# A change to a kernel

A Trainium2 kernel in raw Bass. Each change is traced through the code before it is run; then its result is given, and at the end why.

## The inputs

The reference program's inputs, by name, type and shape:

~~~text
x: float32 [128, 64, 128]
adj: float32 [64, 64]
L0_gnn_W1: float32 [128, 128]
L0_gnn_b1: float32 [128]
L0_gnn_W2: float32 [128, 128]
L0_gnn_b2: float32 [128]
L0_ffn_Wg: float32 [128, 8]
L0_ffn_bg: float32 [8]
L0_ffn_W1: float32 [8, 128, 512]
L0_ffn_b1: float32 [8, 512]
L0_ffn_W2: float32 [8, 512, 128]
L0_ffn_b2: float32 [8, 128]
L1_gnn_Wg0: float32 [128, 128]
L1_gnn_bg0: float32 [128]
L1_gnn_Wg1: float32 [128, 128]
L1_gnn_bg1: float32 [128]
L1_gnn_Wih: float32 [4, 512, 128]
L1_gnn_Whh: float32 [4, 512, 128]
L1_gnn_bih: float32 [4, 512]
L1_gnn_bhh: float32 [4, 512]
L1_ffn_W1: float32 [128, 512]
L1_ffn_b1: float32 [512]
L1_ffn_Wg: float32 [512, 8]
L1_ffn_bg: float32 [8]
L1_ffn_Wd: float32 [8, 512, 128]
L1_ffn_bd: float32 [8, 128]
~~~

## The kernel

This version passes the check below. Parts that the changes do not touch are left out, as marked.

~~~python
from contextlib import ExitStack
import concourse.bass as bass
from concourse import mybir
F32 = mybir.dt.float32
I32 = mybir.dt.int32
BF16 = mybir.dt.bfloat16
ALU = mybir.AluOpType
ACT = mybir.ActivationFunctionType
AX = mybir.AxisListType
ds = bass.ds
P = 128
N = 64
D = 128
B = 128
TILES = B * N // P
GT = 4
GROUPS = TILES // GT
GC = GT * P
HID = 512
C = HID // P
E = 8
EPS = 1e-5
SKIPS = 4
GATES = 4
FETCHES = GT
SLOT_TILE = 2 * P
SLOTS0 = (2 * B * N + E * (SLOT_TILE - 1)) // SLOT_TILE * SLOT_TILE
# ... lines 28 to 33 stand in the diff
SECT = 64
PASSES = 3
LEAVES = (0, 10, 20, 27, HALF)
RANGE, MARGIN = 2.002, 1e-3
REACH = 3e-7
CLOSE = 3e-5
SEED = 1597463007.0
AHEAD = 8
TINY = 1e-30
NUDGE = 1e-15
HUGE = 1e12
STRETCH = 4.0
# ... lines 46 to 51 stand in the diff
    def __init__(self, eng, sem):
        self.eng, self.sem, self.n = eng, sem, 0
    def __call__(self, ins):
        ins.then_inc(self.sem, 1)
        self.n += 1
        self.eng.wait_ge(self.sem, self.n)
    def put(self, ins):
        ins.then_inc(self.sem, 1)
        self.n += 1
        return self.n
    def need(self, n):
        if n:
            self.eng.wait_ge(self.sem, n)
    def reset(self):
        if self.n:
            self.eng.wait_ge(self.sem, self.n)
            self.eng.sem_inc(self.sem, -self.n)
        self.n = 0
def sweep(eng, step, last=GROUPS):
    for g in range(3):
        step(g, g % 2, g // 2)
    turns = (last - 4) // 2
    with eng.Fori(0, turns) as i:
        step(i * 2 + 3, 1, i + 1)
        step(i * 2 + 4, 0, i + 2)
    for g in range(2 * turns + 3, last + 1):
        step(g, g % 2, g // 2)
# ... lines 79 to 81 left out
def spectrum(nc, k, sem, A, loads, x_tok):
    with ExitStack() as own:
        def sb(name, shape, dtype=F32):
            return own.enter_context(nc.sbuf_tensor("h_" + name, shape, dtype))
# ... lines 86 to 107 left out
        diag2, coup2, need = sb("diag2", [P, HALF]), sb("coup2", [P, HALF]), sb("need", [P, N])
        step_t, trial, met, ratio, alike = (
            sb(n, [P, SECT]) for n in ("step_t", "trial", "met", "ratio", "alike"))
        order, fold, least, nlo, nwidth, hits, where = (
# ... lines 112 to 120 left out
        ps, ident, ones, BDU, BDUT, BDAT = k.ps, k.ident, k.ones, k.BDU, k.BDUT, k.BDAT
# ... lines 122 to 131 left out
        ch, s_load = k.ch, k.s_load
        block = own.enter_context(nc.Block())
        @block.sync
        def _(sp):
            for h in range(2):
                sp.dma_start(A[:, h * N:(h + 1) * N], loads["adj"]).then_inc(s_adj, 16)
            for q in range(4):
                r = slice(q * TILES // 4, (q + 1) * TILES // 4)
                sp.dma_start(k.X[:, r, :], x_tok[:, r, :]).then_inc(s_x, 16)
            for dst, src in loads["rows"](rows, rows2):
                sp.dma_start(dst, src).then_inc(s_rows, 16)
            for dst, src in loads["raw"](raw):
                sp.dma_start(dst, src).then_inc(s_raw, 16)
            sp.wait_ge(s_const, CONSTS)
            for dst, src in loads["rest"]:
                sp.dma_start(dst, src).then_inc(s_load, 16)
            sp.wait_ge(s_load, 16 * len(loads["rest"]))
        @block.gpsimd
        def _(pool):
            pool.memset(ident[:, :], 0.0).then_inc(s_pool, 1)
            pool.memset(pivot[:, :], 0.0).then_inc(s_pool, 1)
# ... lines 153 to 161 stand in the diff
            pool.affine_select(out=ident[:, :], in_=ident[:, :], compare_op=ALU.not_equal, fill=1.0, base=0,
                               pattern=[[-1, P]], channel_multiplier=1).then_inc(s_pool, 1)
            pool.memset(pivot[:, N:N + 1], 1.0).then_inc(s_const, 1)
            pool.wait_ge(s_const, CONSTS - 1)
            pool.affine_select(out=k.upper[:, :], in_=k.upper[:, :], compare_op=ALU.is_ge, fill=1.0, base=0,
                               pattern=[[-1, P]], channel_multiplier=1).then_inc(s_const, 1)
# ... lines 168 to 171 left out
            for n, (away, value) in enumerate(((0, 0.5), (1, -0.5), (1 - P, 0.5))):
                pool.wait_ge(s_pool, 4 + n)
                pool.affine_select(out=k.jump[:, :], in_=k.jump[:, :], compare_op=ALU.not_equal, fill=value, base=away,
                                   pattern=[[-1, P]], channel_multiplier=1).then_inc(s_pool, 1)
# ... lines 176 to 213 left out
        def _(act):
# ... lines 215 to 249 left out
            for n in range(2 * SKIPS):
                act.wait_ge(s_turn, n + 1)
                dst = (k.w_ihT, k.w_hhT)[n // SKIPS]
# ... lines 253 to 662 left out
        last = dve.bn_stats(k.st6[:, ds(g * GT + j, 1), :].rearrange("p a s -> p (a s)"),
                            k.X[:, ds(g * GT + j, 1), :].rearrange("p a d -> p (a d)"))
# ... lines 665 to 671 left out
    link(dve.scalar_tensor_tensor(out=k.va[:, :], in0=k.va[:, :], scalar=0.25, in1=k.vb[:, :],
                                  op0=ALU.mult, op1=ALU.add))
# ... lines 674 to 687 left out
        last = dve.tensor_scalar(k.ZB[u][:, j * P:(j + 1) * P],
                                 k.X[:, ds(g * GT + j, 1), :].rearrange("p a d -> p (a d)"),
                                 k.mean[:, ds(g * GT + j, 1)], k.rstd[:, ds(g * GT + j, 1)],
                                 ALU.subtract, ALU.mult)
    last.then_inc(s_z, 1)
def group_of(buf, g):
    return buf[:, ds(g * GT, GT), :]
# ... lines 695 to 698 left out
def layer_gnn0(nc, k, sem):
    s_stats, mixed, h_ready, dn_done, o_ready, back_done, added = (
        sem("a_" + n) for n in "stats mixed h dn o back added".split())
    MIX, DN, BACK = k.ps[0:2], k.ps[2:4], k.ps[4:6]
# ... lines 703 to 705 left out
        block = own.enter_context(nc.Block())
# ... lines 707 to 726 left out
        def _(act):
            for g in range(GROUPS):
                u = g % 2
                act.wait_ge(mixed, g + 1)
                if g >= 2:
                    act.wait_ge(dn_done, g - 1)
                act.activation(HT[u][:, :], MIX[u][:, :], ACT.Relu, bias=k.b_g0up[:, :]).then_inc(h_ready, 1)
# ... lines 734 to 759 left out
    link(dve.tensor_reduce(out=m, in_=scores, axis=AX.X, op=ALU.max))
# ... lines 761 to 763 left out
    link(dve.tensor_reduce(out=top, in_=t, axis=AX.X, op=ALU.max))
    link(dve.tensor_tensor(out, t, top[:, :, None].to_broadcast([P, tiles, E]), ALU.is_equal))
def rows_of_tiles(dram):
    return dram.rearrange("(t p) d -> p t d", p=P)
def keep_normalized(sp, k, z, z_ready, kept):
    zt = rows_of_tiles(z)
    def step(g, u, r):
        if isinstance(g, int) and g == GROUPS:
            return
        sp.wait_ge(z_ready, g + 1)
        sp.dma_start(group_of(zt, g), k.ZB[u][:, :].rearrange("p (t d) -> p t d", d=D)).then_inc(kept[u], 16)
    sweep(sp, step)
    for u in range(2):
        sp.wait_ge(kept[u], 16 * GROUPS // 2)
def gate0(nc, k, sem, z):
    s_std, s_std_done = sem("b_std"), sem("b_std_done")
    z_ready, turned, turned_sb, logits, logits_sb, s_ex, s_exd = (
        sem("b_z"), sem("b_turned"), sem("b_turned_sb"), sem("b_logits"), sem("b_logits_sb"),
        sem("b_ex"), sem("b_exd"))
    kept = [sem(f"b_kept{u}") for u in range(2)]
    TR, GA = [k.ps[0], k.ps[1]], [k.ps[2], k.ps[3]]
    with ExitStack() as own:
        m1 = own.enter_context(nc.sbuf_tensor("b_m1", [P, TILES], F32))
        m2 = own.enter_context(nc.sbuf_tensor("b_m2", [P, TILES], F32))
        ex = own.enter_context(nc.sbuf_tensor("b_ex", [P, TILES], F32))
        tm = own.enter_context(nc.sbuf_tensor("b_tm", [P, TILES, E], F32))
        block = own.enter_context(nc.Block())
        @block.sync
        def _(sp):
            keep_normalized(sp, k, z, z_ready, kept)
        @block.vector
        def _(dve):
# ... lines 796 to 799 left out
            def step(g, u, r):
                first = isinstance(g, int) and g == 0
                v, before = 1 - u, r - 1 + u
                if not (isinstance(g, int) and g >= GROUPS - 1):
                    if not first:
                        dve.wait_ge(turned, g)
                        dve.wait_ge(kept[v], before * 16 + 16)
                    normalize(dve, k, g + 1, v, z_ready)
                if not first:
                    dve.wait_ge(logits, g)
                    dve.tensor_tensor(group_of(k.LG, g - 1),
                                      GA[v][:, 0:GT * E].rearrange("p (t e) -> p t e", e=E),
                                      k.b_gate0[:, None, :].to_broadcast([P, GT, E]), ALU.add).then_inc(logits_sb, 1)
# ... lines 813 to 825 left out
        def _(act):
            norm_root(act, k, s_std, s_std_done)
            def step(g, u, r):
                if isinstance(g, int) and g == GROUPS:
                    return
                act.wait_ge(turned, g + 1)
                if not (isinstance(g, int) and g < 2):
                    act.wait_ge(logits, g - 1)
                act.activation(k.ZS[u][:, :], TR[u][:, :], ACT.Copy).then_inc(turned_sb, 1)
            sweep(act, step)
            act.wait_ge(s_ex, 1)
            act.activation(ex[:, :], m2[:, :], ACT.Exp).then_inc(s_exd, 1)
        @block.tensor
        def _(pe):
            def step(g, u, r):
                first, end = isinstance(g, int) and g == 0, isinstance(g, int) and g == GROUPS
                v = 1 - u
                if not end:
                    pe.wait_ge(z_ready, g + 1)
                    if not (isinstance(g, int) and g < 2):
                        pe.wait_ge(turned_sb, g - 1)
                    for j in range(GT):
                        c = slice(j * P, (j + 1) * P)
                        last = pe.transpose(TR[u][:, c], k.ZB[u][:, c], k.ident[:, :])
                    last.then_inc(turned, 1)
                if not first:
                    pe.wait_ge(turned_sb, g)
                    if not (isinstance(g, int) and g < 3):
                        pe.wait_ge(logits_sb, g - 2)
                    for j in range(GT):
                        last = pe.matmul(GA[v][:, j * E:(j + 1) * E], k.ZS[v][:, j * P:(j + 1) * P],
                                         k.w_gate0[:, :], start=True, stop=True)
# ... lines 858 to 865 stand in the diff
        H = [own.enter_context(nc.sbuf_tensor(f"j_H{u}", [P, C, GC], F32)) for u in range(2)]
        sc = own.enter_context(nc.sbuf_tensor("j_sc", [P, GC], F32))
        sel = own.enter_context(nc.sbuf_tensor("j_sel", [P, E], F32))
        m = own.enter_context(nc.sbuf_tensor("j_m", [P, TILES], F32))
        tm = own.enter_context(nc.sbuf_tensor("j_tm", [P, TILES, E], F32))
# ... lines 871 to 877 stand in the diff
            norm_scale(dve, k, link, s_std, s_std_done)
            link(dve.tensor_reduce(out=sel[:, :], in_=k.ident[:, :].rearrange("p (c q) -> p q c", c=C)[:, 0:E, :],
                                   axis=AX.X, op=ALU.add))
            link.reset()
            normalize(dve, k, 0, 0, z_ready)
            def step(g, u, r):
                first = isinstance(g, int) and g == 0
                v, before = 1 - u, r - 1 + u
                if not first:
                    dve.wait_ge(scores, g)
                    if not (isinstance(g, int) and g < 2):
                        dve.wait_ge(logits, g - 1)
                    dve.tensor_copy(sc[:, :], SC[:, :]).then_inc(scores_sb, 1)
                if not (isinstance(g, int) and g >= GROUPS - 1):
                    if not first:
                        dve.wait_ge(turned, g)
                        dve.wait_ge(kept[v], before * 16 + 16)
                    normalize(dve, k, g + 1, v, z_ready)
                if not first:
                    dve.wait_ge(logits, g)
                    dve.tensor_tensor(group_of(k.LG, g - 1), GA[:, 0:GT * E].rearrange("p (t e) -> p t e", e=E),
                                      k.b_gate1[:, None, :].to_broadcast([P, GT, E]), ALU.add).then_inc(logits_sb, 1)
            sweep(dve, step)
            dve.wait_ge(logits_sb, GROUPS)
            pick_first(dve, link, k, k.LG[:, :, :], TILES, k.K1[:, :, :], m[:, :], tm[:, :, :])
            dve.tensor_tensor(k.LG[:, :, :], k.LG[:, :, :], m[:, :, None].to_broadcast([P, TILES, E]),
                              ALU.subtract).then_inc(s_ex, 1)
            dve.wait_ge(s_exd, 1)
# ... lines 906 to 909 left out
        def _(act):
            norm_root(act, k, s_std, s_std_done)
            def step(g, u, r):
                if isinstance(g, int) and g == GROUPS:
                    return
                act.wait_ge(turned, g + 1)
                if not (isinstance(g, int) and g < 2):
                    act.wait_ge(up, (g - 1) * C)
                act.activation(k.ZS[u][:, :], TR[u][:, :], ACT.Copy).then_inc(turned_sb, 1)
                for c in range(C):
                    act.wait_ge(up, g * C + (c + 1))
                    if c == 0 and not (isinstance(g, int) and g < 2):
                        act.wait_ge(scores, g - 1)
                    act.activation(H[u][:, c, :], UP[c][:, :], ACT.Gelu, bias=k.b_up1[:, c:c + 1]).then_inc(gelu, 1)
            sweep(act, step)
            act.wait_ge(s_ex, 1)
            act.activation(tm[:, :, :], k.LG[:, :, :], ACT.Exp).then_inc(s_exd, 1)
        @block.tensor
        def _(pe):
            def step(g, u, r):
                first, end = isinstance(g, int) and g == 0, isinstance(g, int) and g == GROUPS
                v = 1 - u
                if not end:
                    pe.wait_ge(z_ready, g + 1)
                    if not (isinstance(g, int) and g < 2):
                        pe.wait_ge(turned_sb, g - 1)
# ... lines 936 to 938 left out
                    last.then_inc(turned, 1)
                if not first:
                    pe.wait_ge(gelu, g * C)
                    if not (isinstance(g, int) and g < 2):
                        pe.wait_ge(scores_sb, g - 1)
# ... lines 944 to 946 left out
                    last.then_inc(scores, 1)
                if not end:
                    pe.wait_ge(turned_sb, g + 1)
                    for c in range(C):
                        pe.matmul(UP[c][:, :], k.w_up1[:, c * P:(c + 1) * P], k.ZS[u][:, :],
                                  start=True, stop=True).then_inc(up, 1)
                if not first:
                    pe.wait_ge(scores_sb, g)
                    if not (isinstance(g, int) and g < 2):
                        pe.wait_ge(logits_sb, g - 1)
                    for j in range(GT):
                        last = pe.matmul(GA[:, j * E:(j + 1) * E], sc[:, j * P:(j + 1) * P], sel[:, :],
# ... lines 959 to 972 stand in the diff
            return own.enter_context(nc.sbuf_tensor(f"{tag}_{name}", shape, dtype))
        M, tot, S, slot, prod = (mine(x, [P, E, TILES]) for x in ("M", "tot", "S", "slot", "prod"))
        ones = mine("ones", [P, E * TILES])
        cnt, nb, end, off = (mine(x, [P, E]) for x in ("cnt", "nb", "end", "off"))
        fill, steps = mine("fill", [P, E, most]), mine("steps", [P, most])
        te, ef = mine("te", [1, tiles, E]), mine("ef", [1, tiles])
        pos = mine("pos", [P, TILES])
        part = mine("part", [P, TILES], I32)
        before_lo = [mine(f"before_lo{c}", [P, TILES]) for c in range(n)]
        hi = [mine(f"hi{c}", [P, TILES]) for c in range(n)]
        above = [mine(f"above{b}", [P, P]) for b in range(DEEP)]
        summed = mine("summed", [P, cols_])
# ... lines 985 to 990 stand in the diff
            def by_expert(buf):
                return buf[:, :, :].rearrange("p t e -> p e t")
            link(dve.memset(zero[:, :], 0.0))
            if n == 2:
                dve.tensor_tensor(M[:, :, :], by_expert(choices[0]), by_expert(choices[1]), ALU.add).then_inc(marks, 1)
            else:
                dve.tensor_copy(M[:, :, :], by_expert(choices[0])).then_inc(marks, 1)
            link(dve.memset(ones[:, :], 1.0))
            link(dve.tensor_scalar(steps[:, :], k.irow[:, 0:most], float(block), None, ALU.mult))
# ... lines 1000 to 1031 left out
            link(dve.tensor_scalar(ef[:, :], ef[:, :], float(E - 1), None, ALU.min))
            link(dve.tensor_copy(k.expert[:, 0:tiles], ef[:, :]))
            link.reset()
            dve.sem_inc(placed, 1)
            dve.sem_inc(oh_used, DEEP)
            with dve.Fori(0, TILES * n // DEEP) as i:
                for b in range(DEEP):
                    t, c = i * (DEEP // n) + b // n, b % n
                    dve.wait_ge(oh_used, i * DEEP + (b + 1))
                    dve.tensor_scalar(ohh[b][:, :], k.irow[:, 0:cols_], hi[c][:, ds(t, 1)], k.token[:, ds(t, 1)],
                                      ALU.is_equal, ALU.mult).then_inc(oh_ready, 1)
# ... lines 1043 to 1049 stand in the diff
            act.wait_ge(placed, 1)
            with act.Fori(0, TILES * n // DEEP) as i:
                for b in range(DEEP):
                    t, c = i * (DEEP // n) + b // n, b % n
                    act.wait_ge(oh_used, i * DEEP + (b + 1))
                    act.activation(above[b][:, :], k.irow[:, 0:P], ACT.Sign,
                                   bias=before_lo[c][:, ds(t, 1)]).then_inc(ab_ready, 1)
        @program.tensor
        def _(pe):
            pe.wait_ge(marks, 1)
            pe.matmul(RANK[:, :], k.upper[:, :], M[:, :, :].rearrange("p e t -> p (e t)"), start=True, stop=True)
            pe.matmul(TOT[:, :], k.ones[:, :], M[:, :, :].rearrange("p e t -> p (e t)"),
                      start=True, stop=True).then_inc(counted, 1)
            pe.matmul(LIST[:, 0:cols_], k.ident[:, :], zero[:, :], start=True, stop=False)
            with pe.Fori(0, TILES * n // DEEP) as i:
                for b in range(DEEP):
                    pe.wait_ge(oh_ready, i * DEEP + (b + 1))
                    pe.wait_ge(ab_ready, i * DEEP + (b + 1))
                    pe.matmul(LIST[:, 0:cols_], above[b][:, :], ohh[b][:, :], start=False, stop=False).then_inc(oh_used, 1)
            pe.matmul(LIST[:, 0:cols_], k.ident[:, :], zero[:, :], start=False, stop=True).then_inc(listed, 1)
            pe.wait_ge(s_kept, 1)
            pe.matmul(SEATS[:, 0:cols_], k.jump[:, :], summed[:, :], start=True, stop=True).then_inc(listed, 1)
def experts(nc, k, sem, tag, z, y, slots, w_up_all, w_up, w_dn, b_up, b_dn):
    w_ready, turned, turned_sb, up, gelu, dn, y_ready, copied = (
        sem(f"{tag}_{n}") for n in "w turned turned_sb up gelu dn y copied".split())
    fetched, stored = ([sem(f"{tag}_{n}{u}") for u in range(2)] for n in ("fetched", "stored"))
    TR, UP, Y = k.ps[0:2], [k.ps[2:4], k.ps[4:6]], k.ps[6:8]
    NT, HALVES = slots // SLOT_TILE, SLOT_TILE // P
    yt = rows_of_tiles(y)
    with ExitStack() as own:
        def mine(name, shape, dtype=F32):
            return [own.enter_context(nc.sbuf_tensor(f"{tag}_{name}{u}", shape, dtype)) for u in range(2)]
        idx = [mine(f"idx{h}_", [P, 1], I32) for h in range(HALVES)]
        Z, ZT, ys = mine("Z", [P, HALVES, P]), mine("ZT", [P, SLOT_TILE]), mine("ys", [P, HALVES, D])
        H = mine("H", [P, C, SLOT_TILE])
        w1, b1 = mine("w1", [P, HID]), mine("b1", [P, C])
        block = own.enter_context(nc.Block())
        @block.gpsimd
        def _(pool):
            def step(t, u, r):
                if isinstance(t, int) and t == NT:
                    return
                if not (isinstance(t, int) and t < 2):
                    pool.wait_ge(turned, t - 1)
                for h in range(HALVES):
                    pool.tensor_copy(idx[h][u][:, :], k.sitter[:, ds(t * HALVES + h, 1)]).then_inc(copied, 1)
                pool.wait_ge(copied, HALVES)
                pool.sem_inc(copied, -HALVES)
                for h in range(HALVES):
                    pool.indirect_dma_start(Z[u][:, h, :], None, z,
                                            bass.IndirectOffsetOnAxis(ap=idx[h][u][:, 0:1], axis=0)
                                            ).then_inc(fetched[u], 16)
            sweep(pool, step, NT)
        @block.vector
        def _(dve):
# ... lines 1105 to 1111 left out
            def step(t, u, r):
# ... lines 1113 to 1118 left out
                if not first:
                    v, before = 1 - u, r - 1 + u
                    b2 = b_dn[:, :, :].rearrange("p e d -> p (e d)")
                    kinds = 1 if w_up is not None else HALVES
                    es = [dve.value_load(k.expert[0:1, ds(t * kinds + (h - kinds), 1)], min_val=0, max_val=E - 1)
# ... lines 1124 to 1135 left out
        def _(act):
            def turn_out(t, u):
                act.wait_ge(turned, t + 1)
                act.activation(ZT[u][:, :], TR[u][:, 0:SLOT_TILE], ACT.Copy).then_inc(turned_sb, 1)
            def step(t, u, r):
                if isinstance(t, int) and t == NT:
                    return
                if isinstance(t, int) and t == 0:
                    turn_out(0, 0)
                for c in range(C):
                    if c % 2 == 0:
                        act.wait_ge(up, t * C + (c + 2))
                    if c == 0 and not (isinstance(t, int) and t < 2):
                        act.wait_ge(dn, t - 1)
                    act.activation(H[u][:, c, :], UP[u][c // 2][:, c % 2 * SLOT_TILE:(c % 2 + 1) * SLOT_TILE],
                                   ACT.Gelu, bias=(b1[u] if w_up is not None else b_up)[:, c:c + 1]).then_inc(gelu, 1)
                if not (isinstance(t, int) and t == NT - 1):
                    turn_out(t + 1, 1 - u)
            sweep(act, step, NT)
        @block.tensor
        def _(pe):
            def turn(t, u, r):
                pe.wait_ge(fetched[u], (r + 1) * (16 * HALVES))
                if not (isinstance(t, int) and t < 2):
                    pe.wait_ge(turned_sb, t - 1)
                for h in range(HALVES):
                    last = pe.transpose(TR[u][:, h * P:(h + 1) * P], Z[u][:, h, :], k.ident[:, :])
                last.then_inc(turned, 1)
            def step(t, u, r):
# ... lines 1165 to 1168 left out
                if not end:
                    pe.wait_ge(turned_sb, t + 1)
                    if w_up is not None:
                        pe.wait_ge(w_ready, t + 1)
                    if not (isinstance(t, int) and t < 2):
                        pe.wait_ge(gelu, (t - 1) * C)
                    for c in range(C):
                        pe.matmul(UP[u][c // 2][:, c % 2 * SLOT_TILE:(c % 2 + 1) * SLOT_TILE],
                                  (w1[u] if w_up is not None else w_up_all)[:, c * P:(c + 1) * P], ZT[u][:, :],
                                  start=True, stop=True).then_inc(up, 1)
                if not (isinstance(t, int) and t >= NT - 1):
                    turn(t + 1, v, r + u)
                if not first:
                    kinds = 1 if w_up is not None else HALVES
                    es = [pe.value_load(k.expert[0:1, ds(t * kinds + (h - kinds), 1)], min_val=0, max_val=E - 1)
                          for h in range(kinds)]
                    pe.wait_ge(gelu, t * C)
                    if not (isinstance(t, int) and t < 3):
                        pe.wait_ge(y_ready, t - 2)
                    w2 = w_dn[:, :, :, :].rearrange("p e c d -> p (e c d)")
                    for h in range(HALVES):
                        for c in range(C):
                            last = pe.matmul(Y[v][:, h * D:(h + 1) * D], H[v][:, c, h * P:(h + 1) * P],
                                             w2[:, ds(es[h % kinds] * (C * D) + c * D, D)], start=(c == 0), stop=(c == C - 1))
                    last.then_inc(dn, 1)
            sweep(pe, step, NT)
        @block.sync
        def _(sp):
            def step(t, u, r):
                if isinstance(t, int) and t == NT:
                    return
                sp.wait_ge(y_ready, t + 1)
                sp.dma_start(yt[:, ds(t * HALVES, HALVES), :], ys[u][:, :, :]).then_inc(stored[u], 16)
# ... lines 1202 to 1244 stand in the diff
    link(dve.tensor_scalar(out.bitcast(I32), bits.bitcast(I32), -1.0, SEED, ALU.mult, ALU.add))
    for _ in range(3):
        link(dve.tensor_tensor(t, out, half, ALU.mult))
        link(dve.tensor_tensor(t, t, out, ALU.mult))
        link(dve.scalar_tensor_tensor(out=out, in0=t, scalar=1.5, in1=out, op0=ALU.add, op1=ALU.mult))
def gnn1(nc, k, sem, y):
    (scaled, z_ready, mixed, mixed_sb, up, h_ready, dn, o_ready, mix2, h2, used, fed, gated, cell, tanh_c, hid) = (
        sem("d_" + n) for n in
        "scaled z mixed mixed_sb up h dn o mix2 h2 used fed gated cell tanhc hid".split())
    fetched = [sem(f"d_fetched{b}") for b in range(AHEAD)]
    MIX, UP, DN, MIX2, GATE = [k.ps[0], k.ps[7]], k.ps[1], k.ps[2], k.ps[3], k.ps[4:7]
    USED = [0, 2, 3]
    with ExitStack() as own:
        def pair(name):
            return [own.enter_context(nc.sbuf_tensor(f"d_{name}{u}", [P, GC], F32)) for u in range(2)]
        Y = [[own.enter_context(nc.sbuf_tensor(f"d_Y{b}{f}", [P, D], F32)) for f in range(2)] for b in range(AHEAD)]
# ... lines 1261 to 1263 left out
        block = own.enter_context(nc.Block())
        @block.gpsimd
        def _(pool):
            for n in range(TILES):
                b = n % AHEAD
                if n >= AHEAD:
                    pool.wait_ge(used, n + 1 - AHEAD)
                for f in range(2):
                    pool.indirect_dma_start(Y[b][f][:, :], None, y,
                                            bass.IndirectOffsetOnAxis(ap=k.seat[f][:, n:n + 1], axis=0)
                                            ).then_inc(fetched[b], 16)
# ... lines 1275 to 1338 left out
        def _(act):
            def normalized(g):
# ... lines 1341 to 1344 left out
                for j in range(GT):
                    n = g * GT + j
                    last = act.activation(k.ZB[u][:, j * P:(j + 1) * P], k.X[:, n, :], ACT.Identity,
                                          bias=k.mean[:, n:n + 1], scale=k.rstd[:, n:n + 1])
                last.then_inc(z_ready, 1)
            def gate(g):
# ... lines 1351 to 1354 left out
                for n, j in enumerate(USED):
                    last = act.activation(gates[j][u][:, :], GATE[n][:, :], ACT.Tanh if j == 2 else ACT.Sigmoid,
                                          bias=k.b_lstm[:, j:j + 1])
# ... lines 1358 to 1425 left out
    wide, lanes = {2: (4, B), 3: (7, B // 2), 4: (4, B)}[n_skip]
    return wide, lanes, nw // wide * (B // lanes)
def lstm(nc, k, sem):
    fed, gated, cell, tanh_c, hid = sem("e_fed"), sem("e_gated"), sem("e_cell"), sem("e_tanhc"), sem("e_hid")
    with ExitStack() as own:
# ... lines 1431 to 1435 left out
        block = own.enter_context(nc.Block())
# ... lines 1437 to 1450 left out
        def _(pe):
            for p, wide, lanes, pairs, base in plan():
                with pe.Fori(0, pairs) as i:
                    for s in range(p):
                        for u in range(2):
                            n = i * (2 * p) + (base + 2 * s + u)
                            pe.wait_ge(gated, n + 1)
                            used = [0, 2, 3] if s == 0 else [0, 1, 2, 3]
# ... lines 1459 to 1471 left out
        def _(act):
            act.sem_inc(gated, 2)
            for p, wide, lanes, pairs, base in plan():
                with act.Fori(0, pairs) as i:
                    for s in range(p):
                        for u in range(2):
# ... lines 1478 to 1480 left out
                            for j in ([0, 2, 3] if s == 0 else [0, 1, 2, 3]):
                                w = (p - 1) * GATES + j
                                last = act.activation(gates[j][u][:, 0:wide * lanes], k.ps[4 * u + j][:, 0:wide * lanes],
                                                      ACT.Tanh if j == 2 else ACT.Sigmoid,
                                                      bias=k.b_lstm[:, w:w + 1])
# ... lines 1486 to 1518 left out
def add_back(nc, k, sem):
    copied, turned, added, s_stats = sem("f_copied"), sem("f_turned"), sem("f_added"), sem("f_stats")
    with nc.Block() as block:
        @block.scalar
        def _(act):
            def step(g, u, r):
                if isinstance(g, int) and g == GROUPS:
                    return
                if not (isinstance(g, int) and g < 2):
                    act.wait_ge(turned, g - 1)
                act.activation(k.ZS[u][:, :].rearrange("h (b t) -> h b t", t=N),
                               sequences(k.BIG, g).rearrange("h t b -> h b t"), ACT.Copy).then_inc(copied, 1)
            sweep(act, step)
        @block.tensor
        def _(pe):
            def step(g, u, r):
                if isinstance(g, int) and g == GROUPS:
                    return
                pe.wait_ge(copied, g + 1)
                if not (isinstance(g, int) and g < 2):
                    pe.wait_ge(added, g - 1)
                for j in range(GT):
                    c = slice(j * P, (j + 1) * P)
                    last = pe.transpose(k.ps[u][:, c], k.ZS[u][:, c], k.ident[:, :])
                last.then_inc(turned, 1)
            sweep(pe, step)
        @block.vector
        def _(dve):
            def step(g, u, r):
                if isinstance(g, int) and g == GROUPS:
                    return
                dve.wait_ge(turned, g + 1)
                dve.tensor_tensor(group_of(k.X, g), group_of(k.X, g),
                                  k.ps[u][:, :].rearrange("p (t d) -> p t d", d=D), ALU.add).then_inc(added, 1)
                if not (isinstance(g, int) and g < 1):
                    dve.wait_ge(added, g)
                    token_stats(dve, k, g - 1, s_stats)
            sweep(dve, step)
            dve.wait_ge(added, GROUPS)
            token_stats(dve, k, GROUPS - 1, s_stats)
            dve.wait_ge(s_stats, GROUPS)
# ... lines 1560 to 1566 stand in the diff
        def sem(name):
            return ctx.enter_context(nc.semaphore(name))
        ps = [ctx.enter_context(nc.psum_tensor(f"ps{i}", [P, GC], F32)) for i in range(8)]
        X = sb("X", [P, TILES, D])
        BIG = sb("BIG", [P, B * N])
        k = Shared()
        k.ps, k.X, k.BIG = ps, X, BIG
        k.w_g0 = sb("w_g0", [P, 2, D])
        k.w_g1 = sb("w_g1", [P, 2, D])
# ... lines 1576 to 1578 left out
        k.w_up1 = sb("w_up1", [P, HID])
        k.w_gate1 = sb("w_gate1", [P, C, P // C])
        k.w_dn1 = sb("w_dn1", [P, E, C, D])
# ... lines 1582 to 1586 left out
        k.b_up1 = k.bias_cols[:, SKIPS * GATES + E * C:BIAS_ROWS - 1]
# ... lines 1588 to 1594 left out
        k.b_dn1 = sb("b_dn1", [P, E, D])
        k.ident = sb("ident", [P, P])
# ... lines 1597 to 1601 left out
        k.ga, k.gb, k.gm, k.gs = (sb(n, [P, GT]) for n in ("ga", "gb", "gm", "gs"))
        k.irow = sb("irow", [P, IROW])
        k.token = sb("token", [P, TILES])
        k.upper = sb("upper", [P, P])
        k.jump = sb("jump", [P, P])
# ... lines 1607 to 1612 stand in the diff
        k.expert = sb("expert", [1, max(SLOTS0 // SLOT_TILE, SLOTS1 // P)], I32)
        k.st6 = sb("st6", [P, TILES, 6])
        k.mean, k.rstd, k.va, k.vb = (sb(n, [P, TILES]) for n in ("mean", "rstd", "va", "vb"))
        k.ZB = [sb(f"ZB{u}", [P, GC]) for u in range(2)]
        k.ZS = [sb(f"ZS{u}", [P, GC]) for u in range(2)]
        A = sb("A", [N, P])
        k.s_load, k.ch = sem("s_load"), sem("ch")
        def everywhere(v):
            return v.rearrange("(o d) -> o d", o=1).to_broadcast([P, v.shape[0]])
# ... lines 1622 to 1633 left out
        def rows_of(rows, rows2):
            n = SKIPS * GATES
            return [(rows[0:n, :], bih.rearrange("s (j q) -> (s j) q", q=P)),
                    (rows2[:, :], bhh.rearrange("s (j q) -> (s j) q", q=P)),
                    (rows[n:n + E * C, :], f0_b1.rearrange("e (c q) -> (e c) q", q=P)),
                    (rows[n + E * C:BIAS_ROWS - 1, :], f1_b1.rearrange("(c q) -> c q", q=P)),
# ... lines 1640 to 1642 left out
                    for u, w in enumerate((Wih, Whh)) for s in range(SKIPS)]
        early = []
        def early_sem(name):
            early.append(nc.alloc_semaphore(name=name))
            return early[-1]
# ... lines 1648 to 1656 stand in the diff
        experts(nc, k, sem, "c", z0, y0, SLOTS0, None, k.w_up0, k.w_dn0, k.b_up0, k.b_dn0)
        gnn1(nc, k, sem, y0)
# ... lines 1659 to 1667 stand in the diff
        'L1_ffn_bd']
_OUTS = [((128, 64, 128), 'float32')]
def kernel(**inputs):
    import numpy as _np
    import concourse.bacc as _bacc
# ... lines 1673 to 1680 left out
    for i, (shape, dtype) in enumerate(_OUTS):
# ... lines 1682 to 1686 left out
~~~

## The check

Each version is built for the chip and then run in the instruction-level simulator with its race detector on. The run must end, and the outputs must be finite and agree with the reference within bounds. A version can fail by a data race, a semaphore race, a deadlock, NaN or inf, wrong values, a read of memory that it has not written, or a refusal by the build. The simulator fills memory that was never written with NaN and refuses most reads of bytes that still belong to an earlier tile.

## Change 1, to the kernel above

~~~diff
--- before.py
+++ after.py
@@ -28,6 +28,8 @@
 SLOTS1 = -(-((B * N + E * (P - 1)) // P * P) // SLOT_TILE) * SLOT_TILE
 CONSTS = 11 + E
 IROW = max(SLOTS0 // P, P)
+ROW = 2 * D + 1
+NOWHERE = float(1 << 20)
 BIAS_ROWS = SKIPS * GATES + E * C + C + 1
 STEPS = N - 2
 HALF = N // 2
@@ -46,6 +48,7 @@
 NOW = STEPS // 2
 EARLY = (PASSES - 1) * (len(LEAVES) - 2)
 AT_ROOT = GROUPS - 1
+DEPTH, BEHIND = 5, 3
 class Shared:
     pass
 class Chain:
@@ -153,9 +156,9 @@
             consts = [pool.memset(ones[:, :], 1.0), pool.memset(BDU[:, :], 0.0), pool.memset(BDUT[:, :], 0.0), pool.memset(BDAT[:, :], 0.0),
                       pool.memset(k.upper[:, :], 0.0), pool.memset(k.w_gate1[:, :, :], 0.0)]
             consts += [pool.memset(k.prio[:, e:e + 1], float(E - e)) for e in range(E)]
-            consts += [pool.iota(dst, pattern=[pattern], base=0, channel_multiplier=lanes,
-                                 allow_small_or_imprecise_dtypes=True) for dst, pattern, lanes in
-                       ((order, [0, 1], 1), (k.irow[:, :], [1, IROW], 0), (k.token[:, :], [P, TILES], 1))]
+            consts += [pool.iota(dst, pattern=[pattern], base=base, channel_multiplier=lanes,
+                                 allow_small_or_imprecise_dtypes=True) for dst, pattern, lanes, base in
+                       ((order, [0, 1], 1, 0), (k.irow[:, :], [1, IROW], 0, 0), (k.token[:, :], [P, TILES], 1, 1))]
             for ins in consts:
                 ins.then_inc(s_const, 1)
             pool.wait_ge(s_pool, 2)
@@ -858,8 +861,8 @@
                     last.then_inc(logits, 1)
             sweep(pe, step)
 def gate1(nc, k, sem, z):
-    s_std, s_std_done, z_ready, turned, turned_sb, up, gelu, scores, scores_sb, logits, logits_sb, s_ex, s_exd = (
-        sem(f"j_{n}") for n in "std std_done z turned turned_sb up gelu scores scores_sb logits logits_sb ex exd".split())
+    s_std, s_std_done, z_ready, turned, turned_sb, up, gelu, scores, scores_sb, logits, logits_sb, s_ex, s_exd, s_x = (
+        sem(f"j_{n}") for n in "std std_done z turned turned_sb up gelu scores scores_sb logits logits_sb ex exd x".split())
     kept = [sem(f"j_kept{u}") for u in range(2)]
     TR, UP, SC, GA = k.ps[0:2], k.ps[2:6], k.ps[6], k.ps[7]
     with ExitStack() as own:
@@ -871,7 +874,17 @@
         block = own.enter_context(nc.Block())
         @block.sync
         def _(sp):
-            keep_normalized(sp, k, z, z_ready, kept)
+            zt = rows_of_tiles(z)
+            def step(g, u, r):
+                if isinstance(g, int) and g == GROUPS:
+                    return
+                sp.wait_ge(z_ready, g + 1)
+                sp.dma_start(group_of(zt, g)[:, :, 0:D], k.ZB[u][:, :].rearrange("p (t d) -> p t d", d=D)).then_inc(kept[u], 16)
+                sp.dma_start(group_of(zt, g)[:, :, D:2 * D], group_of(k.X, g)).then_inc(s_x, 16)
+            sweep(sp, step)
+            for u in range(2):
+                sp.wait_ge(kept[u], 16 * GROUPS // 2)
+            sp.wait_ge(s_x, 16 * GROUPS)
         @block.vector
         def _(dve):
             link = Chain(dve, k.ch)
@@ -959,14 +972,14 @@
                                          start=True, stop=True)
                     last.then_inc(logits, 1)
             sweep(pe, step)
-def route(nc, k, sem, tag, choices, slots, block):
+def route(nc, k, sem, tag, choices, slots, block, beside=None):
     marks, counted, oh_ready, ab_ready, oh_used, listed, placed = (
         sem(f"{tag}_{n}") for n in "marks counted oh ab used listed placed".split())
     n = len(choices)
     cols_, tiles = slots // P, slots // block
     most = B * N // block
     RANK, TOT, LIST, SEATS = k.ps[0], k.ps[1], k.ps[2], k.ps[3]
-    s_kept = sem(f"{tag}_kept")
+    s_kept, s_beside = sem(f"{tag}_kept"), sem(f"{tag}_beside")
     DEEP = 4
     with ExitStack() as own:
         def mine(name, shape, dtype=F32):
@@ -985,6 +998,12 @@
         ohh = [mine(f"ohh{b}", [P, cols_]) for b in range(DEEP)]
         zero = mine("zero", [P, cols_])
         program = own.enter_context(nc.Block())
+        @program.sync
+        def _(sp):
+            if beside is not None:
+                sp.dma_start(rows_of_tiles(beside)[:, :, 2 * D:2 * D + 1], k.W1[:, :, None],
+                             allow_slow_non_contiguous=True).then_inc(s_beside, 16)
+                sp.wait_ge(s_beside, 16)
         @program.vector
         def _(dve):
             link = Chain(dve, k.ch)
@@ -1043,7 +1062,11 @@
             dve.wait_ge(listed, 1)
             dve.tensor_copy(summed[:, :], LIST[:, 0:cols_]).then_inc(s_kept, 1)
             dve.wait_ge(listed, 2)
-            link(dve.tensor_copy(k.sitter[:, 0:cols_], SEATS[:, 0:cols_]))
+            link(dve.tensor_scalar(k.sitter[:, 0:cols_], SEATS[:, 0:cols_], -1.0, 0.0, ALU.add, ALU.max))
+            if n == 1:
+                link(dve.tensor_scalar(zero[:, :], SEATS[:, 0:cols_], 0.0, NOWHERE, ALU.is_equal, ALU.mult))
+                link(dve.scalar_tensor_tensor(out=k.place[:, 0:cols_], in0=SEATS[:, 0:cols_], scalar=-1.0,
+                                              in1=zero[:, :], op0=ALU.add, op1=ALU.add))
             link.reset()
         @program.scalar
         def _(act):
@@ -1202,43 +1225,113 @@
             sweep(sp, step, NT)
             sp.wait_ge(stored[0], 16 * ((NT + 1) // 2))
             sp.wait_ge(stored[1], 16 * (NT // 2))
-def fetch_rows(pool, k, y, Y, fetched, used, tile_of, turns):
-    for n in range(turns):
-        b = n % FETCHES
-        if n >= FETCHES:
-            pool.wait_ge(used, n + 1 - FETCHES)
-        for f in range(2):
-            t, c = tile_of(n, f)
-            pool.indirect_dma_start(Y[b][f][:, :], None, y,
-                                    bass.IndirectOffsetOnAxis(ap=k.seat[c][:, t:t + 1], axis=0)
-                                    ).then_inc(fetched[b], 16)
-def combine1(nc, k, sem, y, out_tok):
-    used, s_out = (sem(f"v_{n}") for n in "used out".split())
-    fetched = [sem(f"v_fetched{b}") for b in range(FETCHES)]
-    STEPS_ = TILES // 2
+def experts_out(nc, k, sem, z, out):
+    turned, turned_sb, up, gelu, dn, y_ready = (
+        sem("g_" + n) for n in "turned turned_sb up gelu dn y".split())
+    fetched = [sem(f"g_fetched{b}") for b in range(DEPTH)]
+    placed = [sem(f"g_placed{b}") for b in range(DEPTH)]
+    TR, UP, Y = k.ps[0:2], [k.ps[2:4], k.ps[4:6]], k.ps[6:8]
+    NT, HALVES = SLOTS1 // SLOT_TILE, SLOT_TILE // P
     with ExitStack() as own:
-        Y = [[own.enter_context(nc.sbuf_tensor(f"v_Y{u}{f}", [P, D], F32)) for f in range(2)] for u in range(FETCHES)]
+        def mine(name, shape, count):
+            return [own.enter_context(nc.sbuf_tensor(f"g_{name}{u}", shape, F32)) for u in range(count)]
+        Z = [mine(f"Z{b}_", [P, ROW], HALVES) for b in range(DEPTH)]
+        ys = [mine(f"ys{b}_", [P, D], HALVES) for b in range(DEPTH)]
+        ZT, H = mine("ZT", [P, SLOT_TILE], 2), mine("H", [P, C, SLOT_TILE], 2)
         block = own.enter_context(nc.Block())
         @block.gpsimd
         def _(pool):
-            fetch_rows(pool, k, y, Y, fetched, used, lambda s, f: (s * 2 + f, 0), STEPS_)
+            def fetch(t):
+                if t >= DEPTH:
+                    pool.wait_ge(y_ready, t - DEPTH + 1)
+                for h in range(HALVES):
+                    pool.indirect_dma_start(Z[t % DEPTH][h][:, :], None, z,
+                                            bass.IndirectOffsetOnAxis(ap=k.sitter[:, t * HALVES + h:t * HALVES + h + 1], axis=0)
+                                            ).then_inc(fetched[t % DEPTH], 16)
+            def place(t):
+                pool.wait_ge(y_ready, t + 1)
+                for h in range(HALVES):
+                    pool.indirect_dma_start(out, bass.IndirectOffsetOnAxis(ap=k.place[:, t * HALVES + h:t * HALVES + h + 1], axis=0),
+                                            ys[t % DEPTH][h][:, :], None, bounds_check=B * N - 1, oob_is_err=False
+                                            ).then_inc(placed[t % DEPTH], 16)
+            for t in range(NT + BEHIND):
+                if t < NT:
+                    fetch(t)
+                if t >= BEHIND:
+                    place(t - BEHIND)
+            for b in range(DEPTH):
+                pool.wait_ge(placed[b], 16 * HALVES * len(range(b, NT, DEPTH)))
         @block.vector
         def _(dve):
-            with dve.Fori(0, STEPS_ // FETCHES) as i:
-                for b in range(FETCHES):
-                    dve.wait_ge(fetched[b], i * 32 + 32)
-                    for f in range(2):
-                        t = i * (2 * FETCHES) + (2 * b + f)
-                        xt = k.X[:, ds(t, 1), :].rearrange("p a d -> p (a d)")
-                        last = dve.scalar_tensor_tensor(out=xt, in0=Y[b][f][:, :], scalar=k.W1[:, ds(t, 1)],
-                                                        in1=xt, op0=ALU.mult, op1=ALU.add)
-                    last.then_inc(used, 1)
-        @block.sync
-        def _(sp):
-            with sp.Fori(0, STEPS_) as s:
-                sp.wait_ge(used, s + 1)
-                sp.dma_start(out_tok[:, ds(s * 2, 2), :], k.X[:, ds(s * 2, 2), :]).then_inc(s_out, 16)
-            sp.wait_ge(s_out, 16 * STEPS_)
+            link = Chain(dve, k.ch)
+            b2 = k.b_dn1[:, :, :].rearrange("p e d -> p (e d)")
+            for t in range(NT):
+                u, b = t % 2, t % DEPTH
+                es = [dve.value_load(k.expert[0:1, t * HALVES + h:t * HALVES + h + 1], min_val=0, max_val=E - 1)
+                      for h in range(HALVES)]
+                dve.wait_ge(dn, t + 1)
+                if t >= DEPTH:
+                    dve.wait_ge(placed[b], 16 * HALVES * (t // DEPTH))
+                got = [link.put(dve.tensor_tensor(ys[b][h][:, :], Y[u][:, h * D:(h + 1) * D], b2[:, ds(es[h] * D, D)], ALU.add))
+                       for h in range(HALVES)]
+                for h in range(HALVES):
+                    link.need(got[h])
+                    last = dve.scalar_tensor_tensor(out=ys[b][h][:, :], in0=ys[b][h][:, :], scalar=Z[b][h][:, 2 * D:2 * D + 1],
+                                                    in1=Z[b][h][:, D:2 * D], op0=ALU.mult, op1=ALU.add)
+                last.then_inc(y_ready, 1)
+            link.reset()
+        @block.scalar
+        def _(act):
+            def turn_out(t):
+                act.wait_ge(turned, t + 1)
+                if t >= 2:
+                    act.wait_ge(up, (t - 1) * C)
+                act.activation(ZT[t % 2][:, :], TR[t % 2][:, 0:SLOT_TILE], ACT.Copy).then_inc(turned_sb, 1)
+            turn_out(0)
+            for t in range(NT):
+                u = t % 2
+                if t >= 2:
+                    act.wait_ge(dn, t - 1)
+                for c in range(C):
+                    if c % 2 == 0:
+                        act.wait_ge(up, t * C + (c + 2))
+                    act.activation(H[u][:, c, :], UP[u][c // 2][:, c % 2 * SLOT_TILE:(c % 2 + 1) * SLOT_TILE],
+                                   ACT.Gelu, bias=k.b_up1[:, c:c + 1]).then_inc(gelu, 1)
+                if t + 1 < NT:
+                    turn_out(t + 1)
+        @block.tensor
+        def _(pe):
+            w2 = k.w_dn1[:, :, :, :].rearrange("p e c d -> p (e c d)")
+            def turn(t):
+                pe.wait_ge(fetched[t % DEPTH], (t // DEPTH + 1) * (16 * HALVES))
+                if t >= 2:
+                    pe.wait_ge(turned_sb, t - 1)
+                for h in range(HALVES):
+                    last = pe.transpose(TR[t % 2][:, h * P:(h + 1) * P], Z[t % DEPTH][h][:, 0:D], k.ident[:, :])
+                last.then_inc(turned, 1)
+            turn(0)
+            for t in range(NT + 1):
+                u = t % 2
+                if t < NT:
+                    pe.wait_ge(turned_sb, t + 1)
+                    if t >= 2:
+                        pe.wait_ge(gelu, (t - 1) * C)
+                    for c in range(C):
+                        pe.matmul(UP[u][c // 2][:, c % 2 * SLOT_TILE:(c % 2 + 1) * SLOT_TILE], k.w_up1[:, c * P:(c + 1) * P],
+                                  ZT[u][:, :], start=True, stop=True).then_inc(up, 1)
+                if t >= 1:
+                    es = [pe.value_load(k.expert[0:1, (t - 1) * HALVES + h:(t - 1) * HALVES + h + 1], min_val=0, max_val=E - 1)
+                          for h in range(HALVES)]
+                    pe.wait_ge(gelu, t * C)
+                    if t >= 3:
+                        pe.wait_ge(y_ready, t - 2)
+                    for h in range(HALVES):
+                        for c in range(C):
+                            last = pe.matmul(Y[1 - u][:, h * D:(h + 1) * D], H[1 - u][:, c, h * P:(h + 1) * P],
+                                             w2[:, ds(es[h] * (C * D) + c * D, D)], start=(c == 0), stop=(c == C - 1))
+                    last.then_inc(dn, 1)
+                if t + 1 < NT:
+                    turn(t + 1)
 def inverse_root(dve, link, k, v, out, bits, half, t):
     link(dve.tensor_scalar(bits.bitcast(I32), v.bitcast(I32), 1, None, ALU.logical_shift_right))
     link.put(dve.tensor_scalar(half, v, -0.5, None, ALU.mult))
@@ -1560,7 +1653,6 @@
 def gnn_ffn_kernel(nc, x, adj, g0_W1, g0_b1, g0_W2, g0_b2, f0_Wg, f0_bg, f0_W1, f0_b1, f0_W2, f0_b2,
                    g1_W0, g1_b0, g1_W1, g1_b1, Wih, Whh, bih, bhh, f1_W1, f1_b1, f1_Wg, f1_bg, f1_Wd, f1_bd, out):
     x_tok = x.rearrange("b n d -> (b n) d").rearrange("(t p) d -> p t d", p=P)
-    out_tok = out.rearrange("b n d -> (b n) d").rearrange("(t p) d -> p t d", p=P)
     with ExitStack() as ctx:
         def sb(name, shape, dtype=F32):
             return ctx.enter_context(nc.sbuf_tensor(name, shape, dtype))
@@ -1607,6 +1699,7 @@
         k.prio = sb("prio", [P, E])
         k.LG = sb("LG", [P, TILES, E])
         k.K1, k.K2 = sb("K1", [P, TILES, E]), sb("K2", [P, TILES, E])
+        k.place = k.K2[:, :, :].rearrange("p t e -> p (t e)")[:, 0:SLOTS1 // P].bitcast(I32)
         k.W1, k.W2 = sb("W1", [P, TILES]), sb("W2", [P, TILES])
         k.seat = [sb(f"seat{u}", [P, TILES], I32) for u in range(2)]
         k.sitter = sb("sitter", [P, SLOTS0 // P], I32)
@@ -1648,9 +1741,9 @@
         spectrum(nc, k, early_sem, A, {"adj": adj, "rows": rows_of, "raw": raw_of, "rest": rest}, x_tok)
         nc.clear_and_free_semaphores(early)
         nc.all_engine_barrier()
-        z0, z1 = (nc.dram_tensor(f"z{u}", (B * N, D), F32, kind="Internal").ap() for u in range(2))
+        z0 = nc.dram_tensor("z0", (B * N, D), F32, kind="Internal").ap()
+        z1 = nc.dram_tensor("z1", (B * N, ROW), F32, kind="Internal").ap()
         y0 = nc.dram_tensor("y0", (SLOTS0, D), F32, kind="Internal").ap()
-        y1 = nc.dram_tensor("y1", (SLOTS1, D), F32, kind="Internal").ap()
         layer_gnn0(nc, k, sem)
         gate0(nc, k, sem, z0)
         route(nc, k, sem, "r", [k.K1, k.K2], SLOTS0, SLOT_TILE)
@@ -1659,9 +1752,8 @@
         lstm(nc, k, sem)
         add_back(nc, k, sem)
         gate1(nc, k, sem, z1)
-        route(nc, k, sem, "t", [k.K1], SLOTS1, P)
-        experts(nc, k, sem, "g", z1, y1, SLOTS1, k.w_up1, None, k.w_dn1, k.b_up1, k.b_dn1)
-        combine1(nc, k, sem, y1, out_tok)
+        route(nc, k, sem, "t", [k.K1], SLOTS1, P, z1)
+        experts_out(nc, k, sem, z1, out.rearrange("b n d -> (b n) d"))
 _INS = ['x', 'adj', 'L0_gnn_W1', 'L0_gnn_b1', 'L0_gnn_W2', 'L0_gnn_b2', 'L0_ffn_Wg', 'L0_ffn_bg', 'L0_ffn_W1',
         'L0_ffn_b1', 'L0_ffn_W2', 'L0_ffn_b2', 'L1_gnn_Wg0', 'L1_gnn_bg0', 'L1_gnn_Wg1', 'L1_gnn_bg1', 'L1_gnn_Wih',
         'L1_gnn_Whh', 'L1_gnn_bih', 'L1_gnn_bhh', 'L1_ffn_W1', 'L1_ffn_b1', 'L1_ffn_Wg', 'L1_ffn_bg', 'L1_ffn_Wd',
~~~

### Trace

1. The hunks in order.
- `ROW` = 257 and `NOWHERE` = 2^20; `DEPTH, BEHIND = 5, 3`.
- `k.token` iota base goes from 0 to 1.
- `gate1`: new `s_x`; SP stores `ZB` to `z[:, 0:128]` and `X` to `z[:, 128:256]`.
- `route`: new `beside`, `s_beside`; SP writes `W1` to column 256; `sitter` becomes max(SEATS−1, 0); for n == 1, `k.place` is written and `zero` reused.
- `combine1` and `fetch_rows` go; `experts_out` comes, with banks TR 0–1, UP 2–5, Y 6–7, and `Z`, `ys` five deep.
- `k.place` aliases `K2`; `z1` widens; `y1` and `out_tok` go.

2. Counts. SLOTS1: (8192+1016)//128 = 71, ×128 = 9088, rounded up to 9216; NT = 36, 72 columns. `k.place` takes 72 of K2's 512 words. `sitter` has (16384+2040)//256×2 = 142 columns, enough. `k.expert` is read up to index 71 of max(71, 72) = 72.

3. Semaphores. New: `s_x`, two `*_beside`, and 6+5+5 = 16 in `experts_out`. Removed: 8+4 = 12 for `experts` "g" and 2+4 = 6 for `combine1`. The net is +1. The total cannot be formed, since some `sem` calls are left out.

4. Token shift. `token[p,t]` = 128t+p+1, at most 8192, exact in fp32. An occupied seat gives SEATS = token+1, so `sitter` is the old token. Does an empty seat give exactly 0? `above` holds signs and `jump` holds 0.5, −0.5 and 0.5, so SEATS is a half-difference of integer sums, exact below 2^24. An empty slot has equal neighbouring sums and yields 0. Then `sitter` = max(−1, 0) = 0, as before, and `place` = −1 + 2^20 > 8191, dropped by `bounds_check=B * N - 1, oob_is_err=False`. The lines filling `hi` and `before_lo` are left out. Repeated out-of-range indices write nothing; in-range ones are unique under one choice per token.

5. The new DVE lines in `route`. Each has one PSUM input; `in1=zero` is SBUF. Is `zero` rewritten while PE reads it? Its last reader is the closing `LIST` matmul, which increments `listed` to 1; DVE has passed `wait_ge(listed, 2)`. `link` orders the write of `zero` before its read. K2 was last used in layer 0, blocks earlier. `pick_first` in `gate1` writes `K1`, and route "t" takes only `[k.K1]`. The I32 output from fp32 arithmetic is a cast of exact integers. `place` is written under that name before Pool reads it in the next block.

6. `gate1` stores. `kept[u]` counts stay at 16 per group, so DVE's `before * 16 + 16` is unchanged. `s_x` is awaited only at 16×16 = 256, its full total. Printed DVE lines only read `X` here; lines 906–909 are left out. The APs are [128,4,128] on both sides with 512-byte runs.

7. The `beside` store. 128×64 single elements over 16 engines make 512 descriptors each, far under the 65,535 of the Trainium skill's "DMA: Bandwidth & Descriptors". It is awaited at 16. The write of `W1` in `gate1` is left out; `combine1` read `W1` after `route`, and no printed line of `route` writes it. With `beside=None` the SP program is empty and `s_beside` idle. All 257 columns of all `z1` rows are written before the gathers.

8. Pool. Order: fetch 0,1,2; then fetch t, place t−3. `fetch(5)` waits `y_ready` ≥ 1, then `place(2)` waits ≥ 3. `y_ready` t+1 needs `dn` t+1, issued in PE trip t+1. PE trip t ends with `turn(t+1)`, so `dn` 3 in trip 3 follows `turn(3)`, needing only `fetch(3)`, already issued. In general `place(s)` needs `fetch(s+1)`, issued earlier: no cycle. Reuse of `Z[b]`: DVE readers of tile t−5 are closed by `y_ready` ≥ t−4; PE's transposes of that tile precede `dn`, which precedes `y_ready`. `y_ready` sits on the last of two DVE ops, the same pattern as `last.then_inc(used, 1)` in the removed block, on a queue that the skill's PSUM page calls strict FIFO.

9. `fetched[b]`. PE waits (t//5+1)×32. Could the next fetch on b fill the count? `fetch(t+5)` needs `y_ready` ≥ t+1, which follows `turn(t)`'s wait, so only two DMAs are outstanding and both are demanded. DVE reads `Z` after `dn`, hence after PE's wait.

10. `placed[b]`. DVE at t=5 waits 32 for `place(0)`; `place(5)` needs `y_ready` 6, produced after that wait. At t=35, b=0: 32×7 = 224, from places 0..30. `place(30)` is issued at Pool trip 33 after `fetch(33)` (needs `y_ready` 29): reachable. Final waits: b=0 has 8 tiles, 256; the others 7, 224. These match the 36 places.

11. Banks TR and ZT. `turn(t)` waits `turned_sb` ≥ t−1, the copy of tile t−2 from the same bank. `turn_out(t)` waits `up` ≥ 4(t−1), the last reader of `ZT[t%2]`. At t=2 that is 4, tile 0's four matmuls.

12. Banks UP. Columns c=0,1 share one bank, c=2,3 the other. ACT waits `up` ≥ 4t+2 before c=0 and 4t+4 before c=2, so PE has finished each bank before it is read. PE waits `gelu` ≥ 4(t−1) before rewriting UP[u]. `H[u]` is protected by `dn` ≥ t−1. Cycle test: PE trip t needs `turned_sb` t+1; ACT issues `turn_out(t)` after the gelus of t−1, which need PE trip t−1's ups, and `turned` t+1 from the end of that trip, whose dn part needs `gelu` 4(t−1), from tile t−2. All come earlier.

13. Banks Y. In trip t PE writes tile t−1 to `Y[1-u]`, parity (t−1)%2, matching DVE's `Y[u]`. It waits `y_ready` ≥ t−2, tile t−3 done, the same bank; at t=3 that is 1. The two groups h=0,1 run one after the other, so the second `start` clears bits but keeps the first group's finished data. DVE reads after `dn`.

14. DVE arithmetic. `ys` = (Y + bias)·W1 + X, as `experts` plus `combine1` gave. `link.need(got[h])` closes the read-after-write on `ys`. `ch` reaches 72 and is reset. The scalar `Z[:, 256:257]` sits at byte 1024, aligned; all operands start at partition 0.

15. Registers and space. 72 `value_load` calls per engine are now unrolled in Python rather than in `Fori`; whether registers run out, the Trainium skill does not say. SBUF: Z 10,280 + ys 5,120 + ZT 2,048 + H 8,192 = 25,640 bytes, against about 20.5 KiB for `experts` and 24 KiB of H, `sc`, `tm` and more in `gate1`; growth of the peak is small or nil.

16. Weighing. No printed line yields a race, a cycle or a wrong value. The open risk is a build refusal from registers or the new scatter arguments, neither decided by printed lines. The riskiest new access is the reuse of `ys[b]` under an outstanding scatter, closed by `dve.wait_ge(placed[b], 16 * HALVES * (t // DEPTH))`. The version is expected to pass.

Verdict before the run: it passes the check (chance of passing: 66 in 100).

### Result

The version passed the check. It also gave the right result on a Trainium2 chip.

## Why change 1 passed

A near version produced NaN or inf:

~~~text
NonfiniteError: z1 has 384 nan elements, 1.153846153846154% of the runs that the gather moves
~~~

From that version to this one:

~~~diff
--- before.py
+++ after.py
@@ -29,5 +29,5 @@
 CONSTS = 11 + E
 IROW = max(SLOTS0 // P, P)
-ROW = 2 * D + 4
+ROW = 2 * D + 1
 NOWHERE = float(1 << 20)
 BIAS_ROWS = SKIPS * GATES + E * C + C + 1
~~~

The new gather in `experts_out` fetches whole rows: `Z` tiles are `[P, ROW]` and the source is all of `z1`, declared `(B * N, ROW)`. Every column of `z1` must therefore be written before the first `fetch`. The rule comes from the code and the check: memory never written holds NaN, and the message shows that the gather's source runs are tested for it.

Three stores fill the row. `gate1` writes `[:, :, 0:D]` from `ZB` and `[:, :, D:2 * D]` from `X`; `route` writes `[:, :, 2 * D:2 * D + 1]` from `W1`. That is 128 + 128 + 1 = 257 columns, and `ROW = 2 * D + 1` makes the row exactly that wide.

The near version had `ROW = 2 * D + 4` = 260, leaving columns 257 to 259 unwritten. One gather moves 128 rows: 128 × 3 = 384 NaN elements out of 128 × 260 = 33,280, which is 1.1538%, the figures in the message. The printed compute lines read only `0:D`, `D:2 * D` and `2 * D:2 * D + 1` of `Z`, so the padding would likely not have reached the output on a chip (not run).

The trace in hindsight. Step 7 decided it: "All 257 columns of all `z1` rows are written before the gathers", with step 6 covering the first 256 columns. Step 15 is false in two sizes: the printed tensors of `experts` come to 18,480 bytes per partition (about 18 KiB, not 20.5) and those of `gate1` to 20,768 bytes (about 20 KiB, not 24), so the 25,640 bytes of `experts_out` exceed both. Step 4 is loose at one seat per column: the entry `(1 - P, 0.5)` of `jump` adds two sums there instead of subtracting neighbours. Neither point touches the outcome. Step 4 rested on the left-out lines filling `hi` and `before_lo`; steps 6 and 7 on the left-out end of the DVE program in `gate1`; step 3 could not form the semaphore total. The result settles the doubts of steps 3, 15 and 16: the build accepted the 72 unrolled `value_load` calls per engine, the semaphores and the `bounds_check` scatter. Step 16 named `ys[b]` reuse as riskiest; the near version broke on row width instead.

To carry over. When a DRAM scratch row is widened to pack several fields and is then gathered whole, add up the column ranges of all stores and compare the sum with the row width; padding columns that nothing writes travel with the gather.
